# A change to a kernel

A Trainium2 kernel in Tile for eight cores. Each change is traced through the code before it is run; then its result is given, and at the end why.

## The inputs

From the reference program:

~~~python
kernel_name = 'mk_adj_resnorm_d2_adj_r2_de5e19'
_drawn_inputs = setup_float32
def setup_float32(seed: int=0):
    np.random.seed(seed)
    _w = jnp.asarray
    def _rec_inputs():
        import jax
        import jax.numpy as jnp
        _gk = jax.random.key(0)
        x = -9.806e-05 + 1 * jax.random.normal(jax.random.fold_in(_gk, 1), (2048, 64), jnp.float32)
        _a = jax.random.bernoulli(jax.random.fold_in(_gk, 2), 0.000976562, (2048, 2048))
        _af = _a.astype(jnp.float32)
        adj = _af
        return (x, adj)
    x, adj = _rec_inputs()
    def _L0_gnn_setup():
        import jax, jax.numpy as jnp
        import numpy as np
        N, D_IN, D_OUT = (4096, 64, 64)
        MAX_NEIGH = 100
        DECAY = 0.5
        key = jax.random.key(0)
        k1, k2, k3, k4 = jax.random.split(key, 4)
        stdv = 1.0 / np.sqrt(D_OUT)
        inputs = {'input': jax.random.normal(k1, (N, D_IN), dtype=jnp.float32), 'adj': jax.random.randint(k2, (N, N), 0, 2).astype(jnp.float32), 'weight': jax.random.uniform(k3, (D_IN, D_OUT), minval=-stdv, maxval=stdv, dtype=jnp.float32), 'bias': jax.random.uniform(k4, (D_OUT,), minval=-stdv, maxval=stdv, dtype=jnp.float32)}
        return inputs
    _L0_gnn_all = _L0_gnn_setup()
    _L0_gnn_in = {k: v for k, v in _L0_gnn_all.items() if k in ('weight', 'bias')}
    del _L0_gnn_all
    def _L1_gnn_setup():
        import jax, jax.numpy as jnp
        import numpy as np
        N, D_IN, D_OUT = (8192, 64, 64)
        AVG_DEG = 32.0
        L2_EPS = 1e-12
        key = jax.random.key(0)
        kx, ka, kw, kb = jax.random.split(key, 4)
        X = jax.random.normal(kx, (N, D_IN), dtype=jnp.float32)
        adj = (jax.random.uniform(ka, (N, N)) < AVG_DEG / N).astype(jnp.float32)
        bound = 1.0 / np.sqrt(2 * D_IN)
        W = jax.random.uniform(kw, (2 * D_IN, D_OUT), dtype=jnp.float32, minval=-bound, maxval=bound)
        b = jax.random.uniform(kb, (D_OUT,), dtype=jnp.float32, minval=-bound, maxval=bound)
        return {'X': X, 'adj': adj, 'W': W, 'b': b}
    _L1_gnn_all = _L1_gnn_setup()
    _L1_gnn_in = {k: v for k, v in _L1_gnn_all.items() if k in ('W', 'b')}
    del _L1_gnn_all
    return {'x': x, 'adj': adj, 'L0_gnn_weight': _L0_gnn_in['weight'], 'L0_gnn_bias': _L0_gnn_in['bias'], 'L1_gnn_W': _L1_gnn_in['W'], 'L1_gnn_b': _L1_gnn_in['b']}
def setup_float32(seed=0):
    import zlib
    import numpy as np
    out = dict(_drawn_inputs(seed))
    spreads = {}
    factors = {'L1_gnn_b': 3.942}
    for name, (base, spread) in spreads.items():
        noise = np.random.default_rng([zlib.crc32(name.encode()), seed]).standard_normal(out[name].shape)
        drawn = base * np.exp(spread * noise) if base else spread * noise
        out[name] = jnp.asarray(drawn.astype(out[name].dtype))
    for name, factor in factors.items():
        out[name] = (out[name] * factor).astype(out[name].dtype)
    return out
def setup_inputs():
    return {k: jnp.asarray(v).astype(jnp.bfloat16) for k, v in setup_float32(0).items()}
~~~

## The kernel

This version passes the check below.

~~~python
from concourse import bass, mybir
BF = mybir.dt.bfloat16
F32 = mybir.dt.float32
I16 = mybir.dt.int16
ALU = mybir.AluOpType
ACT = mybir.ActivationFunctionType
ENG = mybir.EngineType
def input_shard_spec():
    return {"adj": (("core_a", "core_b", "hbm"), None)}
def kernel(tc, ins, outs):
    nc = tc.nc
    with tc.sbuf_pool(name="sb", bufs=1) as sb, tc.psum_pool(name="ps", bufs=1) as ps:
        with tc.manual_schedule(engines={ENG.PE, ENG.Activation, ENG.DVE, ENG.SP, ENG.Pool}):
            body(tc, nc, ins, outs, sb, ps)
def body(tc, nc, ins, outs, sb, ps):
    x, adj, w0, b0 = ins["x"], ins["adj"], ins["L0_gnn_weight"], ins["L0_gnn_bias"]
    w1, b1 = ins["L1_gnn_W"], ins["L1_gnn_b"]
    out = outs[0]
    V, S, G, T = nc.vector, nc.scalar, nc.gpsimd, nc.tensor
    one = lambda p, n: nc.const_aps.tensor(1.0, [p, n], BF)
    at = sb.tile([128, 16, 256], BF, name="at")
    for lo, hi in ((12, 16), (6, 12), (0, 6)):
        nc.sync.dma_start_transpose(out=at[:, lo:hi, :], in_=adj[:, 128 * lo:128 * hi])
    wz = sb.tile([128, 256], BF, name="wz")
    V.memset(wz[:], 0.0)
    xs = sb.tile([128, 16, 64], BF, name="xs")
    xo = sb.tile([128, 2, 64], BF, name="xo")
    nc.sync.dma_start(out=xs[:], in_=x[:, :].rearrange("(b p) d -> p b d", p=128))
    pid = nc.sync.partition_id()
    nc.sync.dma_start(out=xo[:], in_=x[bass.ds(pid * 256, 256), :].rearrange("(t p) d -> p t d", p=128))
    G.dma_start(out=wz[0:64, 0:128].rearrange("k (s o) -> k s o", s=2),
                        in_=w1[:, :].rearrange("(s k) o -> k s o", s=2))
    G.dma_start(out=wz[0:64, 128:192], in_=w0[:, :])
    ident = sb.tile([128, 128], BF, name="ident")
    V.memset(ident[:], 0.0)
    tri = sb.tile([128, 128], BF, name="tri")
    V.memset(tri[:], -128.0)
    rx = sb.tile([128, 2, 192], BF, name="rx")
    V.memset(rx[:], 0.0)
    for t in range(2):
        V.memset(rx[64 * t:64 * t + 64, t, 0:64], -1.0 / 64)
    eps1 = sb.tile([128, 1], F32, name="eps1")
    V.memset(eps1[:], 1e-5)
    def diag(ap, n, fill, op, base=0):
        G.affine_select(out=ap, in_=ap, compare_op=op, fill=fill, base=base, pattern=[[-1, n]], channel_multiplier=1)
    diag(ident[:], 128, 1.0, ALU.not_equal)
    diag(tri[:], 128, 0.0, ALU.is_ge)
    diag(tri[:], 128, 12800.0, ALU.not_equal)
    for t in range(2):
        diag(rx[64 * t:64 * t + 64, t, 0:64], 64, 63.0 / 64, ALU.not_equal)
    b0c = sb.tile([128, 1], BF, name="b0c")
    for h in range(2):
        G.dma_start(out=b0c[64 * h:64 * h + 64, :], in_=b0[:].unsqueeze(1))
    b0f = sb.tile([128, 1], F32, name="b0f")
    b1b = sb.tile([128, 64], BF, name="b1b")
    G.dma_start(out=b1b[:], in_=b1[:].unsqueeze(0).to_broadcast([128, 64]))
    G.tensor_copy(b0f[:], b0c[:])
    wm = sb.tile([128, 1], F32, name="wm")
    S.activation(out=wm[:], in_=eps1[:], func=ACT.Sqrt)
    pw0 = ps.tile([128, 512], F32, name="pw0", tag="pv", bufs=5)
    def warm(n):
        for _ in range(n):
            T.matmul(pw0[:], lhsT=one(128, 128), rhs=one(128, 512), start=True, stop=True)
    warm(7)
    su = ps.tile([128, 512], F32, name="su", tag="su")
    m = sb.tile([128, 16, 256], BF, name="m")
    w = sb.tile([128, 16, 256], I16, name="w")
    def mask(lo, hi):
        V.tensor_scalar(out=m[:, lo:hi, :], in0=at[:, lo:hi, :], scalar1=0.0, scalar2=None, op0=ALU.not_equal)
    pS = ps.tile([128, 2, 16], F32, name="pS", tag="pG1")
    after = sb.tile([128, 2, 16], BF, name="after")
    def count(lo, hi):
        for b in range(hi - 1, max(lo, 1) - 1, -1):
            for t in range(2):
                T.matmul(pS[:, t, 0:b], lhsT=m[:, b, 128 * t:128 * t + 128], rhs=one(128, b),
                         start=(b == 15 and t == 0), stop=(b == 1), skip_group_check=True)
        hi = min(hi, 15)
        V.tensor_scalar(out=after[:, :, lo:hi], in0=pS[:, :, lo:hi], scalar1=-128.0, scalar2=None, op0=ALU.mult)
    def spread(ap, b):
        for t in range(2):
            T.matmul(ap[:, 128 * t:128 * t + 128], lhsT=after[:, t, b:b + 1].to_broadcast([128, 128]), rhs=ident[:],
                     start=False, stop=True, skip_group_check=True)
    def own(b0_):
        pv = ps.tile([128, 2, 256], F32, name="pv", tag="pv", bufs=5)
        for k in range(2):
            T.matmul(pv[:, k, :], lhsT=tri[:], rhs=m[:, b0_ + k, :], start=(k == 0), stop=(b0_ + k == 15),
                     skip_group_check=True)
        return pv, b0_
    def carry(pvb):
        pv, b0_ = pvb
        for k in (1, 0):
            if b0_ + k < 15:
                spread(pv[:, k, :], b0_ + k)
        return pvb
    def evac(pvb, eng, k0=0, k1=2):
        pv, b0_ = pvb
        if eng is S:
            S.activation(out=w[:, b0_ + k0:b0_ + k1, :], in_=pv[:, k0:k1, :], func=ACT.Relu)
        else:
            V.tensor_scalar(out=w[:, b0_ + k0:b0_ + k1, :], in0=pv[:, k0:k1, :], scalar1=0.0, scalar2=None,
                            op0=ALU.max)
    def agg(t, bs):
        for b in bs:
            for h in range(2):
                T.matmul(pG[t][h * 64:(h + 1) * 64, :], lhsT=xs[:, b + h, :],
                         rhs=w[:, b + h, 128 * t:128 * t + 128].bitcast(BF),
                         start=(b == 14), stop=(b == 0), tile_position=(0, 64 * h))
    mask(14, 16)
    mask(12, 14)
    count(14, 16)
    c14 = own(14)
    cc2 = sb.tile([128, 2, 64], BF, name="cc2")
    S.copy(out=cc2[:], in_=rx[:, 0, 0:64].unsqueeze(1).to_broadcast([128, 2, 64]))
    T.matmul(su[:, 256:384], lhsT=cc2[:].rearrange("k a b -> k (a b)"), rhs=wz[:, 0:128], start=True, stop=True)
    T.matmul(su[:, 384:448], lhsT=wz[:, 128:256], rhs=ident[:, 0:64], start=True, stop=True)
    w0t = sb.tile([128, 2, 64], BF, name="w0t")
    S.copy(out=w0t[:], in_=su[:, 384:448].unsqueeze(1).to_broadcast([128, 2, 64]))
    for t in range(2):
        S.copy(out=rx[64 * t:64 * t + 64, t, 64:192], in_=su[64 * t:64 * t + 64, 256:384])
    count(12, 14)
    c12 = own(12)
    carry(c14)
    T.matmul(su[:, 0:192], lhsT=w0t[:].rearrange("k a b -> k (a b)"), rhs=rx[:, 0, :], start=True, stop=True)
    rg = sb.tile([128, 192], BF, name="rg")
    evac(c14, S)
    evac(carry(c12), S)
    S.copy(out=rg[:], in_=su[:, 0:192])
    mask(8, 12)
    mask(6, 8)
    count(6, 12)
    c10 = own(10)
    c8 = own(8)
    evac(carry(c10), S)
    evac(carry(c8), S)
    c6 = own(6)
    mask(2, 6)
    mask(0, 2)
    carry(c6)
    count(0, 6)
    evac(c6, V)
    c4 = own(4)
    c2 = own(2)
    evac(carry(c4), S)
    evac(carry(c2), V)
    for b in (1, 0):
        lb = ps.tile([128, 256], F32, name=f"l{b}", tag="pv", bufs=5)
        T.matmul(lb[:], lhsT=tri[:], rhs=m[:, b, :], start=True, stop=False, skip_group_check=True)
        spread(lb[:], b)
        S.activation(out=w[:, b, :], in_=lb[:], func=ACT.Relu)
    px = su[:, 192:256].bitcast(BF)
    T.transpose(px, xo[:].rearrange("p t d -> p (t d)"), ident[:])
    xt = sb.tile([128, 128], BF, name="xt")
    V.tensor_scalar(out=xt[:], in0=px, scalar1=b0f[:], scalar2=None, op0=ALU.add)
    pG = [ps.tile([128, 128], F32, name=f"pG{t}", tag=f"pG{t}") for t in range(2)]
    for t in range(2):
        agg(t, range(14, -1, -2))
    U = [ps.tile([128, 64], F32, name=f"U{t}", tag="pv", bufs=5) for t in range(2)]
    W = [ps.tile([128, 128], F32, name=f"W{t}", tag="pv", bufs=5) for t in range(2)]
    gt = [sb.tile([128, 128], BF, name=f"gt{t}") for t in range(2)]
    for t in range(2):
        S.activation(out=gt[t][:], in_=pG[t][:], func=ACT.Copy, scale=float(2 ** 27))
    T.matmul(U[0][:], lhsT=xt[:], rhs=rx[:, 0, 0:64], start=True, stop=False)
    T.matmul(U[0][:], lhsT=gt[0][:], rhs=rg[:, 0:64], start=False, stop=True)
    T.matmul(U[1][:], lhsT=xt[:], rhs=rx[:, 1, 0:64], start=True, stop=False)
    T.matmul(W[0][:], lhsT=xt[:], rhs=rx[:, 0, 64:192], start=True, stop=False)
    T.matmul(W[0][:], lhsT=gt[0][:], rhs=rg[:, 64:192], start=False, stop=True)
    T.matmul(W[1][:], lhsT=xt[:], rhs=rx[:, 1, 64:192], start=True, stop=False)
    T.matmul(U[1][:], lhsT=gt[1][:], rhs=rg[:, 0:64], start=False, stop=True)
    T.matmul(W[1][:], lhsT=gt[1][:], rhs=rg[:, 64:192], start=False, stop=True)
    Z = [ps.tile([128, 64], F32, name=f"Z{t}", tag=f"pG{t}") for t in range(2)]
    pD = ps.tile([128, 2], F32, name="pD", tag="su")
    def degrees(bs):
        for t in range(2):
            for b in bs:
                T.matmul(pD[:, t:t + 1], lhsT=at[:, b, t * 128:(t + 1) * 128], rhs=one(128, 1),
                         start=(t == 0 and b == 0), stop=(b == 15), skip_group_check=True)
    degrees(range(16))
    junk = sb.tile([128, 2, 64], F32, name="junk")
    pair = lambda nm: sb.tile([128, 2], F32, name=nm)
    wide = lambda nm, dt: [sb.tile([128, 64], dt, name=f"{nm}{t}") for t in range(2)]
    cols = lambda nm: [sb.tile([128, 1], F32, name=f"{nm}{t}") for t in range(2)]
    mine, P, Qb = wide("mine", BF), wide("P", F32), wide("Qb", BF)
    ss, r, r2 = cols("ss"), cols("r"), cols("r2")
    for t in range(2):
        S.activation(out=junk[:, t, :], in_=U[t][:], func=ACT.Square, accum_out=ss[t][:])
        S.activation(out=r[t][:], in_=ss[t][:], func=ACT.Sqrt, scale=1.0 / 64, bias=1e-5)
        V.reciprocal(r[t][:], r[t][:])
    S.activation(out=mine[0][:], in_=W[0][:, 64:128], func=ACT.Copy, scale=r[0][:])
    V.tensor_scalar(out=mine[1][:], in0=W[1][:, 64:128], scalar1=r[1][:], scalar2=None, op0=ALU.mult)
    every = [sb.tile([128, 8, 64], BF, name=f"every{t}") for t in range(2)]
    with tc.collective(replica_groups=[list(range(8))], shared_outs=[every[0][:], every[1][:]], sems=2) as cc:
        for t in range(2):
            cc.remote_dma_broadcast_einops(every[t][:], mine[t][:], remote_sem=cc.sems[t], repeat="R p f -> S p R f")
        for t in range(2):
            cc.wait_inc(cc.sems[t], 16, acquire=[every[t][:]])
    x1, al, fl, deg = wide("x1", F32), cols("al"), cols("fl"), pair("deg")
    def neighbour(t):
        V.scalar_tensor_tensor(out=P[t][:], in0=W[t][:, 0:64], scalar=r[t][:], in1=b1b[:], op0=ALU.mult, op1=ALU.add)
    def scaled_rows(t):
        V.scalar_tensor_tensor(out=Qb[t][:], in0=P[t][:], scalar=deg[:, t:t + 1], in1=mine[t][:], op0=ALU.mult,
                               op1=ALU.add)
    neighbour(0)
    V.tensor_scalar(out=deg[:], in0=pD[:], scalar1=1.0, scalar2=1.0, op0=ALU.add, op1=ALU.max)
    neighbour(1)
    scaled_rows(0)
    scaled_rows(1)
    for t in range(2):
        S.activation(out=x1[t][:], in_=U[t][:], func=ACT.Copy, scale=r[t][:])
    for t in range(2):
        V.tensor_tensor(out=r2[t][:], in0=r[t][:], in1=r[t][:], op=ALU.mult)
        V.scalar_tensor_tensor(out=fl[t][:], in0=deg[:, t:t + 1], scalar=1e-24 / 64, in1=deg[:, t:t + 1], op0=ALU.mult,
                               op1=ALU.mult)
        V.tensor_scalar(out=al[t][:], in0=ss[t][:], scalar1=r2[t][:], scalar2=64e-5, op0=ALU.mult, op1=ALU.add)
    def start_z(t):
        T.matmul(Z[t][:], lhsT=ident[:], rhs=Qb[t][:], start=True, stop=False)
    def gather(t, bs):
        for b in bs:
            T.matmul(Z[t][:], lhsT=at[:, b, t * 128:(t + 1) * 128], rhs=every[b % 2][:, b // 2, :], start=False,
                     stop=(b == 15))
    start_z(0)
    gather(0, range(0, 16, 2))
    start_z(1)
    gather(1, range(0, 6, 2))
    gather(0, range(1, 16, 2))
    gather(1, range(6, 16, 2))
    gather(1, range(1, 16, 2))
    o, u, fin, j1, j2 = wide("o", F32), wide("u", F32), wide("fin", BF), wide("j1", F32), wide("j2", F32)
    so, s2, p2, sm, n, A, e, mean, rs = [cols(k) for k in ("so", "s2", "p2", "sm", "n", "A", "e", "mean", "rs")]
    full = [sb.tile([32, 8, 256], BF, name=f"full{t}") for t in range(2)]
    tt = lambda eng, a, b, c, op: eng.tensor_tensor(out=a[:], in0=b[:], in1=c[:], op=op)
    def relu(t):
        S.activation(out=o[t][:], in_=Z[t][:], func=ACT.Relu, accum_out=so[t][:])
    def square_sum(t):
        V.scalar_tensor_tensor(out=j1[t][:], in0=o[t][:], scalar=1.0 / 64, in1=o[t][:], op0=ALU.mult, op1=ALU.mult,
                               accum_out=s2[t][:])
    def cross_sum(t):
        V.scalar_tensor_tensor(out=j2[t][:], in0=o[t][:], scalar=1.0 / 32, in1=x1[t][:], op0=ALU.mult, op1=ALU.mult,
                               accum_out=p2[t][:])
    def average(t):
        G.tensor_scalar(out=mean[t][:], in0=so[t][:], scalar1=1.0 / 64, scalar2=None, op0=ALU.mult)
    def size(t):
        S.activation(out=n[t][:], in_=sm[t][:], func=ACT.Sqrt, scale=64.0)
    def root(t):
        S.activation(out=rs[t][:], in_=p2[t][:], func=ACT.Sqrt, bias=A[t][:])
    def combine(t):
        V.scalar_tensor_tensor(out=u[t][:], in0=x1[t][:], scalar=n[t][:], in1=o[t][:], op0=ALU.mult, op1=ALU.add)
    def finish(t):
        V.tensor_scalar(out=fin[t][:], in0=u[t][:], scalar1=mean[t][:], scalar2=rs[t][:], op0=ALU.subtract,
                        op1=ALU.mult)
    out_v = out[:, :].rearrange("(r t q k) d -> t q r (k d)", r=8, t=2, q=32)
    with tc.collective(replica_groups=[list(range(8))], shared_outs=[full[0][:], full[1][:]], sems=2) as cc:
        g = cols("g")
        relu(0)
        S.activation(out=g[0][:], in_=so[0][:], func=ACT.Square, scale=1.0 / 64)
        relu(1)
        average(0)
        average(1)
        square_sum(0)
        cross_sum(0)
        tt(V, sm[0], s2[0], fl[0], ALU.max)
        size(0)
        S.activation(out=g[1][:], in_=so[1][:], func=ACT.Square, scale=1.0 / 64)
        tt(V, e[0], s2[0], g[0], ALU.subtract)
        square_sum(1)
        tt(G, e[1], s2[1], g[1], ALU.subtract)
        tt(V, A[0], sm[0], al[0], ALU.mult)
        tt(V, sm[1], s2[1], fl[1], ALU.max)
        size(1)
        tt(G, A[1], sm[1], al[1], ALU.mult)
        tt(G, A[1], A[1], e[1], ALU.add)
        tt(V, p2[0], p2[0], n[0], ALU.mult)
        tt(V, A[0], A[0], e[0], ALU.add)
        root(0)
        cross_sum(1)
        combine(0)
        tt(V, p2[1], p2[1], n[1], ALU.mult)
        root(1)
        V.reciprocal(rs[0][:], rs[0][:])
        combine(1)
        finish(0)
        V.reciprocal(rs[1][:], rs[1][:])
        finish(1)
        for t in range(2):
            cc.remote_dma_broadcast_einops(full[t][:], fin[t][:], remote_sem=cc.sems[t],
                                           repeat="R (q k) d -> S q R (k d)", sizes={"k": 4})
        for t in range(2):
            cc.wait_inc(cc.sems[t], 16, acquire=[full[t][:]])
    for t in range(2):
        nc.sync.dma_start(out=out_v[t], in_=full[t][:])
~~~

## The check

Each version is built for the chip and then run in the instruction-level simulator with its race detector on. The run must end, and the outputs must be finite and agree with the reference within bounds. A version can fail by a data race, a semaphore race, a deadlock, NaN or inf, wrong values, a read of memory that it has not written, or a refusal by the build. The simulator fills memory that was never written with NaN and refuses most reads of bytes that still belong to an earlier tile. Tile gives a tile its slot at its first write; tiles of one tag take their slots in the order in which the code first writes them, while other ready work may be reordered; a deadlock over slots is found when the kernel is built.

## Change 1, to the kernel above

~~~diff
--- before.py
+++ after.py
@@ -78,8 +78,11 @@
         V.tensor_scalar(out=after[:, :, lo:hi], in0=pS[:, :, lo:hi], scalar1=-128.0, scalar2=None, op0=ALU.mult)
     def spread(ap, b):
         for t in range(2):
-            T.matmul(ap[:, 128 * t:128 * t + 128], lhsT=after[:, t, b:b + 1].to_broadcast([128, 128]), rhs=ident[:],
-                     start=False, stop=True, skip_group_check=True)
+            for g in range(128 // 32):
+                rs_ = slice(32 * g, 32 * g + 32)
+                T.matmul(ap[:, 128 * t + 32 * g:128 * t + 32 * g + 32],
+                         lhsT=after[rs_, t, b:b + 1].to_broadcast([32, 128]), rhs=ident[rs_, rs_],
+                         start=False, stop=True, skip_group_check=True, tile_position=(32 * g, 0))
     def own(b0_):
         pv = ps.tile([128, 2, 256], F32, name="pv", tag="pv", bufs=5)
         for k in range(2):
~~~

### Trace

1. The diff has one hunk, in `spread(ap, b)`. Each 128-row matmul becomes four, with `rs_` covering partitions 0-31, 32-63, 64-95 and 96-127. Stationary operand: `after[rs_, t, b:b+1]` broadcast to [32, 128]. Moving operand: `ident[rs_, rs_]`, [32, 32]. Output: 32 fp32 columns of `ap` at 128t + 32g, on all 128 partitions. New argument: `tile_position=(32 * g, 0)`. It touches `after`, `ident` and the banks of tag `pv`; no tag, semaphore or buffer is added.

2. Are the values the same? The old product put sum over k of after[k]·ident[k, n] = after[n] in column n of every partition. For g = 1, column 32 + j sums k = 32..63 with ident[32..63, 32 + j], which leaves after[32 + j]. Over g = 0, 1, 2, 3 the output columns are 0-31, 32-63, 64-95 and 96-127, and t = 1 adds 128. The arithmetic is unchanged.

3. Are the operands legal? K = 32, M = 128, N = 32. The lhsT and rhs slices both start at partition 32g, and the row of `tile_position` is 32g. The output starts at partition 0, and the column is 0. The Trainium skill's TensorE page requires that match at 0/32/64/96, and all four satisfy it. Both operands are BF. The shape closes as legal.

4. Are the bytes written before they are read? `ident` comes from `V.memset` and `diag(ident[:], 128, 1.0, ...)`, over all 128 partitions. `after[:, :, lo:hi]` is written by `count` on all partitions: `count(14, 16)` fills index 14, `count(12, 14)` fills 12-13, and so on. `carry(c14)` spreads only k = 0, since 15 < 15 is false. Slices of these tiles have the same writers, so this closes.

5. Does accumulation survive? In `own`, `start=(k == 0)` clears the bits of the bank. The k = 0 matmul sets columns 0-255 on all quadrants, and k = 1 overwrites and sets 256-511. The new matmuls have `start=False`, so each adds to its 32 columns. For `lb`, the tri matmul has `start=True` over 256 columns before `spread(lb[:], b)`. The flags are sound.

6. Can two of the new matmuls write one bank at the same time? `pv` is [128, 2, 256] F32: 512 × 4 = 2048 bytes per partition, exactly one bank. First trip: `spread(pv[:, 0, :], 14)`, t = 0, where g = 0 writes columns 0-31 through row tile (32 × 128 at row 0). Next, g = 1 writes columns 32-63 of that bank through the row tile at row 32. M = 128, so both cover all four partition quadrants. Disjoint columns do not separate them, because the bank is one RAM per partition.

7. Does anything order that pair? Both are `T.matmul` calls on PE, next to each other in the loop, with no wait between. Issue order alone is no answer: the TensorE page describes different row tiles running concurrently, with starts about 4 ns apart. The PSUM page says different row tiles cannot access one bank at the same time, and that software must synchronise them. Its measurement gives the collision error at four or more fp32 columns per matmul; here each writes 32. Dependency tracking gives two TensorE instructions only queue order, which is insufficient across row tiles. The suspicion stands.

8. A middle trip and the last: `carry(c8)` has k = 1 then 0, each with t = 0, 1 and g = 0..3, so 16 matmuls go into one bank, rows cycling 0, 32, 64, 96. `spread(lb[:], 0)` does eight into one bank. Every adjacent pair differs in row tile, including g = 3 of t = 0 followed by g = 0 of t = 1.

9. Does the existing `agg` show the same pattern as harmless? It uses `tile_position=(0, 64 * h)` and writes `pG[t][h * 64:(h + 1) * 64, :]`. Those are column tiles on disjoint partitions, which the PSUM page permits in one bank. It does not cover row tiles.

10. Readers: `evac` and the `lb` Relu follow all the spread matmuls through tile dependencies, and matmuls complete in program order, so no new cross-engine hazard appears.

11. Weighing: the algebra, operands, flags and initialisation hold. The one fault is concurrent writes from different row tiles into one PSUM bank, present on the first call of `spread` and unordered on every later one. The expected failure is a PSUM bank conflict reported as a data race, ahead of any comparison of values.

Verdict before the run: it fails with a data race (chance of passing: 8 in 100).

### Result

The version failed with a data race.

~~~text
concourse.bass_interp.WorkerRaceCondition: Worker process crashed during simulation: 1 (exit code 1), 2 (exit code 1), 3 (exit code 1), 4 (exit code 1), 5 (exit code 1), 6 (exit code 1), 7 (exit code 1), 8 (exit code 1)
Worker 1 raised bass_rust.PsumBankConflict: PSUM bank conflict (core 0): PE WRITE(pv_168) and the earlier PE WRITE(pv_168) both use PSUM bank 4, partitions 0-31, and nothing orders them: the earlier instruction is PE instruction #44 and engine PE is only synchronized with PE instructions through #22. PSUM collision: two Tensor Engine matmuls from different row tiles (stationary operands at SBUF partitions 0 and 32, tiling mode 32x128) write the same PSUM bank quadrant (partitions 0-127 and 0-127) without ordering. The PE array runs different row tiles of one tiling mode concurrently; on trn2 t [cut]
Prior Instruction I-187 :  PE Matmult out=[dt.float32@pv_168_set:[[512, 128], [1, 32]]] in=[dt.bfloat16@ident_116_set:[[128, 32], [1, 32]], dt.bfloat16@after_160_set+14:[[32, 32], [0, 128]]] start_tensor_calc=False stop_tensor_calc=True tile_size=(32, 128) tile_position=(0, 0) ldweights=False  layer=timed_kernel
Current Instruction I-188 :  PE Matmult out=[dt.float32@pv_168_set+32:[[512, 128], [1, 32]]] in=[dt.bfloat16@ident_116_set+4128:[[128, 32], [1, 32]], dt.bfloat16@after_160_set+1038:[[32, 32], [0, 128]]] start_tensor_calc=False stop_tensor_calc=True tile_size=(32, 128) tile_position=(32, 0) ldweights=False  layer=timed_kernel
Prior Instruction Traceback:
File "kernel.py", line 14, in kernel
body(tc, nc, ins, outs, sb, ps)
File "kernel.py", line 125, in body
carry(c14)
File "kernel.py", line 96, in carry
spread(pv[:, k, :], b0_ + k)
File "kernel.py", line 83, in spread
T.matmul(ap[:, 128 *
~~~

## Why change 1 failed

Another version passed the same check. Against the failing version:

~~~diff
--- before.py
+++ after.py
@@ -78,11 +78,8 @@
         V.tensor_scalar(out=after[:, :, lo:hi], in0=pS[:, :, lo:hi], scalar1=-128.0, scalar2=None, op0=ALU.mult)
     def spread(ap, b):
         for t in range(2):
-            for g in range(128 // 32):
-                rs_ = slice(32 * g, 32 * g + 32)
-                T.matmul(ap[:, 128 * t + 32 * g:128 * t + 32 * g + 32],
-                         lhsT=after[rs_, t, b:b + 1].to_broadcast([32, 128]), rhs=ident[rs_, rs_],
-                         start=False, stop=True, skip_group_check=True, tile_position=(32 * g, 0))
+            T.matmul(ap[:, 128 * t:128 * t + 128], lhsT=after[:, t, b:b + 1].to_broadcast([128, 128]), rhs=ident[:],
+                     start=False, stop=True, skip_group_check=True)
     def own(b0_):
         pv = ps.tile([128, 2, 256], F32, name="pv", tag="pv", bufs=5)
         for k in range(2):
@@ -150,6 +147,11 @@
         T.matmul(lb[:], lhsT=tri[:], rhs=m[:, b, :], start=True, stop=False, skip_group_check=True)
         spread(lb[:], b)
         S.activation(out=w[:, b, :], in_=lb[:], func=ACT.Relu)
+    pq = [ps.tile([128, 512], F32, name=f"pq{g}", tag="pv", bufs=5) for g in range(2)]
+    for r_ in range(8):
+        for g_ in range(2):
+            T.matmul(pq[g_][:, 64 * r_:64 * r_ + 64], lhsT=after[64 * g_:64 * g_ + 64, 0, r_:r_ + 1].to_broadcast([64, 128]),
+                     rhs=ident[64 * g_:64 * g_ + 64, 64 * g_:64 * g_ + 64], start=True, stop=True, tile_position=(64 * g_, 0))
     px = su[:, 192:256].bitcast(BF)
     T.transpose(px, xo[:].rearrange("p t d -> p (t d)"), ident[:])
     xt = sb.tile([128, 128], BF, name="xt")
~~~

The message names two PE writes to `pv_168`, I-187 at `tile_position=(0, 0)` and I-188 at `tile_position=(32, 0)`, both in bank 4. They are g = 0 and g = 1 of t = 0 in the first `spread`, called from `carry(c14)`. The output slices `ap[:, 128 * t + 32 * g:...]` are disjoint columns, but `pv` is [128, 2, 256] F32, so all of them lie in one 2 KiB bank. With lhsT [32, 128], each write covers all 128 partitions, hence every quadrant.

The deciding rule stands on the PSUM page and in the message: different row tiles of one tiling mode run concurrently and may not write one bank and quadrant unsynchronised. Queue order on PE is not enough; the message says PE is synchronised with its own instructions only through #22, and the prior write is #44.

Hunk 1 of the repair restores one full-array matmul with `rhs=ident[:]` per t. Hunk 2 adds row tiles at rows 0 and 64, but each writes its own `pq` tile of 512 fp32 columns, a bank of its own. No two row tiles then meet in one bank, so this is a cure, not a silenced check.

A chip would be harmed too: the PSUM page reports error 1004 for such pairs at four or more fp32 columns per matmul, and here each writes 32.

The trace in hindsight. The forecast was right. Steps 6 and 7 decided it: one bank of 512 × 4 = 2048 bytes, M = 128 covering all quadrants, row tiles at 0 and 32, and nothing ordering them. The message names exactly the first pair traced.

Recounted: `carry(c14)` spreads only k = 0, since 15 < 15 is false; `carry(c8)` issues 2 × 2 × 4 = 16 matmuls; `spread(lb[:], 0)` issues 8. All hold. 

Step 9 rightly separated `agg`, whose column tiles write disjoint partitions. The result bears out step 7: queue order does not suffice across row tiles. Steps 2 to 5 on values and flags were not run past the conflict. No step leaned on left-out lines.

To carry over. When a matmul is split along its contraction into row tiles, check that no two different row tiles of one tiling mode write the same PSUM bank on the same quadrants unsynchronised; disjoint columns and PE queue order do not separate them.
